# A change to a kernel

A Trainium2 kernel in raw Bass. Each change is traced through the code before it is run; then its result is given, and at the end why.

## The inputs

The reference program's inputs, by name, type and shape:

~~~text
x: float32 [16, 64, 256]
ctx_512: float32 [16, 64, 64]
L0_xattn_Wq: float32 [2048, 256]
L0_xattn_w_kc_q: float32 [16, 128, 192]
L0_xattn_w_kc_kv: float32 [16, 128, 64]
L0_xattn_W_qr: float32 [16, 192, 64]
L0_xattn_W_kr: float32 [16, 64, 64]
L0_xattn_Wo: float32 [256, 2048]
L0_ffn_router_w: float32 [16, 256]
L0_ffn_expert_bias: float32 [16]
L0_ffn_gate_proj: float32 [16, 256, 224]
L0_ffn_up_proj: float32 [16, 256, 224]
L0_ffn_down_proj: float32 [16, 224, 256]
~~~

## The kernel

This version passes the check below. Parts that the changes do not touch are left out, as marked.

~~~python
import math
from contextlib import ExitStack
import numpy as np
import concourse.bass as bass
from concourse import mybir
F32 = mybir.dt.float32
F16 = mybir.dt.float16
I32 = mybir.dt.int32
U32 = mybir.dt.uint32
ALU = mybir.AluOpType
ACT = mybir.ActivationFunctionType
AX = mybir.AxisListType
P = 128
B, S, D = 16, 64, 256
L, DC = 64, 64
H, K, CQ, R = 16, 128, 192, 64
E, F, TOPK = 16, 224, 4
T = B * S // P
IC = D // P
FH = F // 2
NP = H // 2
EPS = 1e-5
HALVES = (slice(0, 64), slice(64, 128))
XR = D + E + 1
CAP = B * S + P
ROWS = E * CAP
PH = 8
SEEN = 5
NT = (B * S * TOPK + PH * P - E) // P + E
UN = 8
NA = 4
BEHIND = 2
XB = 3
SURE = B * S * TOPK // P // UN
NG = -(-(NT + 1) // UN)
NOWHERE = 8192
C_IDN, C_ROPE_C, C_ROPE_S, C_HALF, C_IOTA, C_STEP, C_UPTO, C_G, C_GP, C_FLOOR, C_BASE, C_TRC, C_TRI, C_END = (
    int(v) for v in np.cumsum([0, P, DC, DC, 2, E, E * T, E * E, 1, 1, E, E, E, P]))
def build(nc, x, ctxd, const, wqrp, wkrb, kcqT_a, kcqp_b, wq, kckv, woT, rwT, bias, wgu, wd, out):
    with ExitStack() as es:
        def sb(name, shape, dt=F32):
            return es.enter_context(nc.sbuf_tensor(name, shape, dt))
        def sem(name):
            return es.enter_context(nc.semaphore(name))
        X = sb("X", [P, T, D])
        XNF = sb("XNF", [P, UN * XR])
        XN = XNF[:, 0:T * D].rearrange("p (t i) -> p t i", t=T)
        XNT = sb("XNT", [P, IC, T * P])
        KVD = sb("KVD", [P, B, DC])
        CN = sb("CN", [P, C_END])
        IDN = CN[:, C_IDN:C_IDN + P]
        RC = CN[:, C_ROPE_C:C_ROPE_C + DC]
        RS = CN[:, C_ROPE_S:C_ROPE_S + DC]
        HALF = CN[:, C_HALF:C_HALF + 2]
        IOTA = CN[:, C_IOTA:C_IOTA + E]
        STEP = CN[:, C_STEP:C_STEP + E * T].rearrange("p (e t) -> p e t", e=E)
        UPTO = CN[:, C_UPTO:C_UPTO + E * E].rearrange("p (e f) -> p e f", e=E)
        GCOL = CN[:, C_G:C_G + 1]
        GROW = CN[:, C_GP:C_GP + 1]
        FLOOR = CN[:, C_FLOOR:C_FLOOR + E]
        BASE = CN[:, C_BASE:C_BASE + E]
        TRC = CN[:, C_TRC:C_TRC + E]
        KR = sb("KR", [P, B, DC])
        KVT = sb("KVT", [P, B, L])
        QREG = sb("QREG", [P, H * CQ])
        WQR = QREG[:, NP * CQ:].rearrange("p (q c) -> p q c", q=NP)
        WKR = sb("WKR", [P, NP, P])
        WORK = sb("WORK", [P, 2 * H * K])
        KCA = WORK[:, 0:H * K].rearrange("p (h k) -> p h k", h=H)
        KCB = WORK[:, H * K:H * K + NP * K].rearrange("p (q k) -> p q k", q=NP)
        KT1 = WORK[:, H * K + NP * K:].rearrange("p (b d) -> p b d", d=DC)
        STAGE = sb("STAGE", [P, 2 * H * D])
        WQ = STAGE[:, 0:H * D].rearrange("p (h i) -> p h i", h=H)
        WO = STAGE[:, H * D:].rearrange("p (h i) -> p h i", h=H)
        WD = STAGE[0:FH, :].rearrange("p (e c i) -> p e c i", e=E, c=2)
        KCKV = sb("KCKV", [P, H, DC])
        CA = sb("CA", [P, H, DC])
        CB = sb("CB", [P, NP, 2, DC])
        EK = sb("EK", [P, H, DC])
        M = sb("M", [P, IC, H, DC])
        N = sb("N", [P, NP, D])
        GQ = QREG[:, 0:NP * P].rearrange("p (q n) -> p q n", q=NP)
        PR = WORK[:, 0:1024].rearrange("p (b q l) -> p b q l", b=2, q=NP)
        PT = WORK[:, 1024:2048].rearrange("p (b n) -> p b n", b=2)
        CT = WORK[:, 2048:3072].rearrange("p (q n) -> p q n", q=NP)
        NM = sb("NM", [P, 2, NP])
        SM = sb("SM", [P, 2, NP])
        RI = sb("RI", [P, 2, NP])
        ST6 = sb("ST6", [P, T, 6])
        MV = sb("MV", [P, T, 2])
        VE = sb("VE", [P, T])
        RSTD = sb("RSTD", [P, T])
# ... lines 93 to 96 left out
        MH = sb("MH", [P, 1])
        XE = sb("XE", [P, XB, XR])
        PADR = sb("PADR", [P, XR])
        XN2C = sb("XN2C", [P, IC, P])
        RW = sb("RW", [P, IC, E])
        BI = sb("BI", [P, E])
        LG = sb("LG", [P, E])
# ... lines 104 to 109 left out
        NAT = sb("NAT", [P, TOPK])
        S4 = sb("S4", [P, 1])
        R4 = sb("R4", [P, 1])
        OH = sb("OH", [P, TOPK, E])
        OW = sb("OW", [P, TOPK, E])
        OR = sb("OR", [P, TOPK, E])
        MT = sb("MT", [P, E], F16)
        TRI = sb("TRI", [P, P], F16)
        ONES = sb("ONES", [P, P], F16)
        RUN = sb("RUN", [P, E])
        RK = sb("RK", [P, E])
        PLACE = sb("PLACE", [P, XB, TOPK], I32)
        CMP = sb("CMP", [P, E, T])
        TE = sb("TE", [P, E])
        TR = sb("TR", [P, E])
        CUM = sb("CUM", [P, E, E])
        CS = sb("CS", [P, E])
        CI = sb("CI", [P, E])
        FL = sb("FL", [P, 3, E])
        EG = sb("EG", [P, 3])
        QE = sb("QE", [P, E])
        DQ = sb("DQ", [P, E])
        EXPG = sb("EXPG", [P, 1])
        NEXT = sb("NEXT", [P, 1])
        FROM = sb("FROM", [P, 1])
        BACK = sb("BACK", [P, P])
        MASK = sb("MASK", [P, P])
        DUMMY = sb("DUMMY", [P, 1])
        TAB = sb("TAB", [1, P], I32)
        TABR = sb("TABR", [1, P], I32)
        DIFF = sb("DIFF", [1, P])
        TABN = sb("TABN", [1, P], I32)
        IDX = sb("IDX", [P, UN], U32)
        XG = XNF[:, :].rearrange("p (u i) -> p u i", u=UN)
        XGT = XNT[:, 0, 0:2 * IC * P].rearrange("p (t c n) -> p t c n", t=2, c=IC)
        YW = WORK[:, 0:UN * D].rearrange("p (u i) -> p u i", u=UN)
        WC = sb("WC", [P, UN])
        ZERO = sb("ZERO", [P, D])
        WGU = sb("WGU", [P, E, IC, 2 * F])
        SG = WORK[:, 3072:3072 + 2 * F].rearrange("p (b f) -> p b f", b=2)
        AC = WORK[:, 3584:3584 + 2 * F].rearrange("p (b f) -> p b f", b=2)
        ACT_T = CA[0:FH, :, :].rearrange("p h d -> p (h d)")[:, 0:4 * P].rearrange("p (b c n) -> p b c n", b=2, c=2)
        bank = [es.enter_context(nc.psum_tensor(f"bank{i}", [P, 512], F32)) for i in range(8)]
        ld = {n: sem(f"ld_{n}") for n in ("x0", "x1", "kv", "const", "qr0", "qr1", "kc0", "kc1", "wq0", "wq1", "wq2", "wq3",
                                          "kckv", "wo0", "wo1", "router", "wgu", "wd")}
        setup = sem("setup")
        ln_stats, ln_aggr, ln_eps, ln_rstd, ln_done = (sem(n) for n in ("ln_stats", "ln_aggr", "ln_eps", "ln_rstd", "ln_done"))
        ropa, ropc = sem("rope_products"), sem("rope_done")
# ... lines 158 to 165 left out
        rcp_done, norm_done = sem("rcp_done"), sem("norm_done")
        pt_done, pt_evac = sem("pt_done"), sem("pt_evac")
        ctx_done, ctx_evac = sem("ctx_done"), sem("ctx_evac")
        out_done, x1_done = sem("out_done"), sem("x1_done")
        l2_stats, l2_aggr, l2_eps, l2_rstd, l2_done = (sem(n) for n in ("l2_stats", "l2_aggr", "l2_eps", "l2_rstd", "l2_done"))
        xt2_done, xt2_evac = sem("xt2_done"), sem("xt2_evac")
        rk_read, place_done, tok_done = sem("rk_read"), sem("place_done"), sem("tok_done")
        sent = [sem(f"sent{k}") for k in range(XB)]
        padded, mask_ready, floored = sem("padded"), sem("mask_ready"), sem("floored")
        warm, news_step, news_ready = sem("silu_table"), sem("news_step"), sem("news_ready")
        lg_done, lg_read, rt = sem("lg_done"), sem("lg_read"), sem("router_step")
        top_exp, xtra, wt_done = sem("top_exp"), sem("weights_step"), sem("weights_done")
        casts, mt_done, rk_done, rk = sem("casts"), sem("mt_done"), sem("rk_done"), sem("rank_step")
        tb, tab_done, tab_ready = sem("table_step"), sem("tab_done"), sem("tab_ready")
        x1_stored = sem("x1_stored")
        idx_ready, gathered = sem("idx_ready"), [sem(f"gathered{k}") for k in range(UN)]
        xg_done, xg_evac = sem("xg_done"), sem("xg_evac")
        scaled, added = sem("scaled"), [sem(f"added{k}") for k in range(NA)]
        gu_done, silu_done, act_done = sem("gu_done"), sem("silu_done"), sem("act_done")
        at_done, at_evac = sem("at_done"), sem("at_evac")
        y_done, wc_done = sem("y_done"), sem("wc_done")
        rows = nc.dram_tensor("rows", (ROWS + P, XR), F32, kind="Internal").ap()
        def nth_gather(q, j):
            return 16 * (q + j // UN + 1)
        def nth_add(q, j):
            return 16 * (UN // NA * q + j // NA + 1)
        def no_tile(t):
            return isinstance(t, int) and not 0 <= t < T
        def outside(g):
            return isinstance(g, int) and g < 0
        def first_rows(engine, g, n):
            _, e = nc.values_load_multi_w_load_instructions(
                TABR[0:1, bass.ds(g, n)], engines=(engine,), min_val=0, max_val=ROWS,
                skip_runtime_bounds_check_because="the table is made of minima with the number of rows")
            return list(e)
        def experts(engine, g, n, least=0, most=E - 1):
            _, e = nc.values_load_multi_w_load_instructions(
                TAB[0:1, bass.ds(g, n)], engines=(engine,), min_val=least, max_val=most,
                skip_runtime_bounds_check_because="the table is made of minima with E - 1 and of a count of tiles")
            return list(e)
        def tiles_used(engine):
            return experts(engine, P - 1, 1, B * S * TOPK // P, NT)[0]
        def positive(n):
            return not isinstance(n, int) or n > 0
        def news(engine, g, n):
            _, w = nc.values_load_multi_w_load_instructions(
                TABN[0:1, bass.ds(g, n)], engines=(engine,), min_val=0, max_val=16,
                skip_runtime_bounds_check_because="the table is made of comparisons, times 16")
            return [v & 16 for v in w]
        block = es.enter_context(nc.Block())
        @block.sync
        def _(sp):
            def part(dst, src, g, n):
                h = slice(n * g, n * g + n)
                return sp.dma_start(dst[:, h, :], src[:, h, :])
            for g in range(2):
                part(WQR, wqrp, g, 4).then_inc(ld[f"qr{g}"], 16)
            for g in range(2):
                part(KCA, kcqT_a, g, 8).then_inc(ld[f"kc{g}"], 16)
                part(KCB, kcqp_b, g, 4).then_inc(ld[f"kc{g}"], 16)
            for g in range(4):
                part(WQ, wq, g, 4).then_inc(ld[f"wq{g}"], 16)
            sp.dma_start(KCKV[:, :, :], kckv).then_inc(ld["kckv"], 16)
            for g in range(2):
                part(WO, woT, g, 8).then_inc(ld[f"wo{g}"], 16)
            sp.dma_start(RW[:, :, :], rwT).then_inc(ld["router"], 16)
            sp.dma_start(BI[:, :], bias).then_inc(ld["router"], 16)
            sp.wait_ge(setup, 5)
            sp.dma_start(rows[0:ROWS, :].rearrange("(e c) i -> c e i", c=CAP)[0:P, :, :],
                         PADR[:, :].unsqueeze(1).to_broadcast([P, E, XR])).then_inc(padded, 16)
            sp.dma_start(rows[ROWS:ROWS + P, :], PADR[:, :]).then_inc(padded, 16)
            sp.dma_start(WGU[:, :, :, :], wgu).then_inc(ld["wgu"], 16)
            sp.wait_ge(m_done, 4)
            sp.wait_ge(n_done, 4)
            sp.dma_start(WD, wd).then_inc(ld["wd"], 16)
            def store(t):
                sp.wait_ge(x1_done, t + 1)
                sp.dma_start(out[t * P:(t + 1) * P, :], X[:, t, :]).then_inc(x1_stored, 16)
            def scattered(n):
                for k in range(XB):
                    sp.wait_ge(sent[k], 16 * TOPK * len(range(k, n, XB)))
            def load(q, j, row):
                g = UN * q + j
                k = j % UN
                if positive(g - UN + 1):
                    sp.wait_ge(xg_done, g - UN + 1)
                    sp.wait_ge(wc_done, g - UN + 1)
                    sp.wait_ge(idx_ready, g - UN + 1)
                sp.dma_start(XG[:, k, :], rows[bass.ds(row, P), :]).then_inc(gathered[k], 16)
            def steps(q, ks):
                for k, row in zip(ks, first_rows(mybir.EngineType.SP, UN * q + ks[0] + 1, len(ks))):
                    load(q, k + 1, row)
# ... lines 258 to 262 left out
            store(T - 1)
            sp.wait_ge(tab_ready, 4)
            used = tiles_used(mybir.EngineType.SP)
            row = first_rows(mybir.EngineType.SP, PH, 1)[0]
            scattered(T)
            load(PH // UN, 0, row)
            with sp.Fori(PH // UN, SURE) as q:
                steps(q, range(UN))
            with sp.Fori(SURE, NG) as q:
                with sp.If(used > UN * q):
                    for k in range(UN):
                        with sp.If(used > UN * q + k):
                            steps(q, (k,))
            for n in range(UN * SURE, NT + 1):
                with sp.If(used == n):
                    for g in range(n - NA, n):
                        sp.wait_ge(added[g % NA], nth_add(0, g))
        @block.gpsimd
        def _(gp):
            gp.memset(ZERO[:, :], 0.0).then_inc(setup, 1)
            gp.memset(MH[:, :], -0.5).then_inc(setup, 1)
            gp.memset(CB[:, :, :, :], 0.0).then_inc(cb_zero, 1)
            gp.memset(NAT[:, :], math.e).then_inc(setup, 1)
            gp.memset(PADR[:, 0:D + E], 0.0).then_inc(setup, 1)
            gp.memset(PADR[:, D + E:XR], float(NOWHERE)).then_inc(setup, 1)
            gp.wait_ge(setup, 2)
            for u in range(2):
                gp.wait_ge(ln_eps, u + 1)
                h = slice(T // 2 * u, T // 2 * (u + 1))
                gp.tensor_tensor(RSTD[:, h], VE[:, h], MH[:, :].to_broadcast([P, T // 2]), ALU.pow).then_inc(ln_rstd, 1)
            gp.wait_ge(ld["kv"], 16)
            gp.wait_ge(ld["const"], 16)
            hd = DC // 2
            for lo in (0, hd):
                src = hd - lo
                gp.tensor_tensor(KT1[:, :, lo:lo + hd], KVD[:, :, src:src + hd],
                                 RS[:, lo:lo + hd].unsqueeze(1).to_broadcast([P, B, hd]), ALU.mult).then_inc(ropa, 1)
            gp.wait_ge(ropc, 1)
            def rstd2(t):
                if no_tile(t):
                    return
                gp.wait_ge(l2_eps, t + 1)
                gp.tensor_tensor(RSTD2[:, :], VE2[:, :], MH[:, :], ALU.pow).then_inc(l2_rstd, 1)
            def top(t):
                if no_tile(t):
                    return
                gp.wait_ge(setup, 5)
                gp.wait_ge(rt, 6 * t + 2)
                if positive(t):
                    gp.wait_ge(xtra, 4 * t)
                gp.tensor_tensor(X4[:, :], NAT[:, :], D4[:, :], ALU.pow).then_inc(top_exp, 1)
            def place(t, ks=range(TOPK)):
                if no_tile(t):
                    return
                if t == 0:
                    gp.wait_ge(padded, 32)
                gp.wait_ge(l2_done, t + 1)
                gp.wait_ge(wt_done, t + 1)
                gp.wait_ge(place_done, t + 1)
                for k in ks:
                    gp.indirect_dma_start(out=rows, out_offset=bass.IndirectOffsetOnAxis(ap=PLACE[:, t % XB, k:k + 1], axis=0),
                                          in_=XE[:, t % XB, :], in_offset=None).then_inc(sent[t % XB], 16)
            for i in range(1, T):
                top(i - 2)
                rstd2(i - 1)
                place(i - 2)
            top(T - 2)
            rstd2(T - 1)
            place(T - 2, range(0, TOPK // 2))
            top(T - 1)
            place(T - 2, range(TOPK // 2, TOPK))
            place(T - 1)
            gp.wait_ge(x1_stored, 16 * T)
            def met(*waits):
                waits = [(s, n if isinstance(n, int) else gp.to_reg(n)) for s, n in waits if positive(n)]
                gp.wait_ge(x1_stored, 16 * T)
                for s, n in waits:
                    gp.wait_ge(s, n)
            def add(q, k, new):
                g = UN * q + k
                met((scaled, g + 1), (idx_ready, g + 1), (added[k % NA], nth_add(q, k - NA)),
                    *((added[(k - i) % NA], nth_add(q, k - i) - 16 + new) for i in range(1, NA) if not outside(g - i)))
                gp.indirect_dma_start(out=out, out_offset=bass.IndirectOffsetOnAxis(ap=IDX[:, k:k + 1], axis=0),
                                      in_=YW[:, k, :], in_offset=None, bounds_check=B * S - 1, oob_is_err=False,
                                      compute_op=ALU.add).then_inc(added[k % NA], 16)
            for k in range(PH):
                add(0, k, 16)
            gp.wait_ge(tab_ready, 4)
            gp.wait_ge(news_ready, 1)
            used = tiles_used(mybir.EngineType.Pool)
            def steps(q, ks):
                for k, new in zip(ks, news(mybir.EngineType.Pool, UN * q + ks[0], len(ks))):
                    add(q, k, new)
            with gp.Fori(PH // UN, SURE) as q:
                steps(q, range(UN))
            with gp.Fori(SURE, NG) as q:
                with gp.If(used > UN * q):
                    for k in range(UN):
                        with gp.If(used > UN * q + k):
                            steps(q, (k,))
        @block.scalar
        def _(act):
            def evac(dst, src):
                return act.activation(dst, src, ACT.Copy)
            def part(dst, src, g, n):
                h = slice(n * g, n * g + n)
                return act.dma_start(dst[:, h, :], src[:, h, :])
            for g in range(2):
                part(WKR, wkrb, g, 4).then_inc(ld[f"qr{g}"], 16)
            for g in range(2):
                part(X, x, g, 4).then_inc(ld[f"x{g}"], 16)
            act.dma_start(CN[:, :], const).then_inc(ld["const"], 16)
            act.dma_start(KVD[:, :, :], ctxd).then_inc(ld["kv"], 16)
            def rotated(g):
                act.wait_ge(c_done, g + 1)
                evac(CA[:, 4 * g:4 * g + 4, :], bank[g][:, 0:256].rearrange("p (h d) -> p h d", h=4)).then_inc(c_evac, 1)
                act.wait_ge(cb_zero, 1)
                for u, lo in enumerate(HALVES):
                    evac(CB[lo, 2 * g:2 * g + 2, u, :],
                         bank[g][lo, 2 * P:2 * P + 2 * DC].rearrange("p (q d) -> p q d", q=2)).then_inc(c_evac, 1)
            def compressed(g):
                act.wait_ge(ek_done, g + 1)
                evac(EK[:, 4 * g:4 * g + 4, :],
                     bank[4 + g][:, 0:256].rearrange("p (h d) -> p h d", h=4)).then_inc(ek_evac, 1)
            def absorbed(g):
                act.wait_ge(m_done, g + 1)
                evac(M[:, :, 4 * g:4 * g + 4, :],
                     bank[g][:, :].rearrange("p (c h d) -> p c h d", c=IC, h=4)).then_inc(m_evac, 1)
            def inputs(g):
                act.wait_ge(xt_done, g + 1)
                evac(XNT[:, :, 2 * g * P:(2 * g + 2) * P],
                     bank[4 + g][:, :].rearrange("p (c n) -> p c n", c=IC)).then_inc(xt_evac, 1)
# ... lines 395 to 398 left out
            for g in range(4):
                absorbed(g)
                inputs(g)
            act.wait_ge(setup, 2)
            def queries(t, g):
                if no_tile(t):
                    return
                act.wait_ge(g_done, 2 * t + g + 1)
                if positive(t):
                    act.wait_ge(s_done, 2 * t)
                evac(GQ[:, 4 * g:4 * g + 4, :], bank[g][:, :].rearrange("p (q n) -> p q n", q=4)).then_inc(g_evac, 1)
            def exp(t, b):
                if no_tile(t):
                    return
                act.wait_ge(max_done, 2 * t + b + 1)
                if positive(t):
                    act.wait_ge(pt_done, 2 * t + b - 1)
                for q in range(NP):
                    to = q if b == 0 else q ^ 1
                    act.activation(PR[:, b, to, :], bank[2 + b][:, q * L:(q + 1) * L], ACT.Exp, bias=NM[:, b, q:q + 1],
                                   accum_out=SM[:, b, to:to + 1]).then_inc(exp_done, 1)
            def pt(t, b):
                if no_tile(t):
                    return
                act.wait_ge(pt_done, 2 * t + b + 1)
                if positive(t):
                    act.wait_ge(ctx_done, 2 * t)
                evac(PT[:, b, :], bank[2 + b][:, :]).then_inc(pt_evac, 1)
# ... lines 427 to 436 left out
            def xt2(t):
                if no_tile(t):
                    return
                act.wait_ge(xt2_done, t + 1)
                if positive(t):
                    act.wait_ge(lg_done, t)
                evac(XN2C[:, :, :], bank[7][:, 0:D].rearrange("p (c n) -> p c n", c=IC)).then_inc(xt2_evac, 1)
            def step(i):
# ... lines 445 to 448 left out
                if i == T - 1:
                    act.wait_ge(setup, 5)
                    act.activation(DUMMY[:, :], PADR[:, 0:1], ACT.Silu).then_inc(warm, 1)
                queries(i + 1, 0)
                pt(i, 1)
# ... lines 454 to 459 left out
            for i in range(T):
                step(i)
            def index(q, j):
                g = UN * q + j
                if outside(g):
                    return
                act.wait_ge(gathered[j % UN], nth_gather(q, j))
                n = nth_add(q, j - UN)
                if positive(n):
                    act.wait_ge(added[j % NA], n)
                if isinstance(g, int) and g < PH:
                    act.activation(IDX[:, j % UN:j % UN + 1], XG[:, j % UN, D + E:XR], ACT.Copy).then_inc(idx_ready, 1)
                    return
                act.activation(IDX[:, j % UN:j % UN + 1], MASK[:, bass.ds(g, 1)], ACT.Identity,
                               bias=XG[:, j % UN, D + E:XR]).then_inc(idx_ready, 1)
            def rows_t(q, j):
                g = UN * q + j
                if outside(g):
                    return
                act.wait_ge(xg_done, g + 1)
                if positive(g - 1):
                    act.wait_ge(gu_done, g - 1)
                evac(XGT[:, j % 2, :, :], bank[0][:, 0:IC * P].rearrange("p (c n) -> p c n", c=IC)).then_inc(xg_evac, 1)
            def silu(q, j):
                g = UN * q + j
                if outside(g):
                    return
                act.wait_ge(gu_done, g + 1)
                if positive(g - 1):
                    act.wait_ge(act_done, g - 1)
                act.activation(SG[:, j % 2, :], bank[2 + j % 2][:, 0:F], ACT.Silu).then_inc(silu_done, 1)
            def act_t(q, j):
                g = UN * q + j
                if outside(g):
                    return
                act.wait_ge(at_done, g + 1)
                if positive(g - 1):
                    act.wait_ge(y_done, g - 1)
                evac(ACT_T[:, j % 2, :, :], bank[1][0:FH, 0:2 * P].rearrange("p (c n) -> p c n", c=2)).then_inc(at_evac, 1)
            def steps(q, ks):
                for k in ks:
                    rows_t(q, k + 1)
                    index(q, k + 1)
                    silu(q, k)
                    act_t(q, k - 1)
            def tail(q, k):
                act_t(q, k - 1)
# ... lines 507 to 513 left out
            for k in range(1, PH - 1):
                steps(0, (k,))
            act.wait_ge(tab_ready, 4)
            act.wait_ge(mask_ready, 1)
            steps(0, (PH - 1,))
            used = tiles_used(mybir.EngineType.Activation)
            with act.Fori(PH // UN, SURE) as q:
                steps(q, range(UN))
            with act.Fori(SURE, NG) as q:
                with act.If(used >= UN * q):
                    for k in range(UN):
                        with act.If(used > UN * q + k):
                            steps(q, (k,))
                        with act.If(used == UN * q + k):
                            tail(q, k)
        @block.vector
        def _(dve):
            def output_weights(j):
                dve.wait_ge(n_done, j + 1)
                dve.tensor_copy(N[:, 2 * j:2 * j + 2, :],
                                bank[(6, 7, 4, 5)[j]][:, :].rearrange("p (h o) -> p h o", h=2)).then_inc(n_evac, 1)
            for u in range(2):
                half = range(T // 2 * u, T // 2 * (u + 1))
                dve.wait_ge(ld[f"x{u}"], 16)
                for t in half:
# ... lines 539 to 543 left out
                dve.tensor_scalar(VE[:, half.start:half.stop], MV[:, half.start:half.stop, 1], EPS, None,
                                  ALU.add).then_inc(ln_eps, 1)
            def normalize(u):
                dve.wait_ge(ln_rstd, u + 1)
                for t in range(T // 2 * u, T // 2 * (u + 1)):
                    dve.tensor_scalar(XN[:, t, :], X[:, t, :], MV[:, t, 0:1], RSTD[:, t:t + 1],
                                      ALU.subtract, ALU.mult).then_inc(ln_done, 1)
            normalize(0)
            dve.wait_ge(ld["kv"], 16)
            dve.wait_ge(ld["const"], 16)
            dve.tensor_tensor(KR[:, :, :], KVD[:, :, :], RC[:, :].unsqueeze(1).to_broadcast([P, B, DC]),
                              ALU.mult).then_inc(ropa, 1)
            dve.wait_ge(ropa, 3)
            dve.tensor_tensor(KR[:, :, :], KR[:, :, :], KT1[:, :, :], ALU.add).then_inc(ropc, 1)
            normalize(1)
            dve.wait_ge(kvt_done, 1)
            for v in range(2):
                dve.tensor_copy(KVT[:, :, :].rearrange("p (c v) l -> p v c l", v=2)[:, v, :, :],
                                bank[4 + v][:, :].rearrange("p (c l) -> p c l", c=B // 2)).then_inc(kvt_evac, 1)
            dve.wait_ge(setup, 2)
            def maximum(t, b):
                if no_tile(t):
                    return
                dve.wait_ge(s_done, 2 * t + b + 1)
                dve.tensor_reduce(NM[:, b, :], bank[2 + b][:, :].rearrange("p (q l) -> p q l", q=NP), AX.X, ALU.max,
                                  negate=True).then_inc(max_done, 1)
            def norm(t, b):
                if no_tile(t):
                    return
                u = 2 * t + b
                dve.wait_ge(exp_done, NP * (u + 1))
                dve.reciprocal(RI[:, b, :], SM[:, b, :]).then_inc(rcp_done, 1)
                dve.wait_ge(rcp_done, u + 1)
                dve.tensor_tensor(PR[:, b, :, :], PR[:, b, :, :], RI[:, b, :].unsqueeze(2).to_broadcast([P, NP, L]),
                                  ALU.mult).then_inc(norm_done, 1)
            def wait_alone(s, n):
                dve.wait_ge(setup, 2)
                dve.wait_ge(s, n)
            def residual(t):
# ... lines 583 to 626 left out
            def weights_scale(t):
                r = 6 * t
                dve.wait_ge(top_exp, t + 1)
                dve.tensor_reduce(S4[:, :], X4[:, :], AX.X, ALU.add).then_inc(xtra, 1)
                dve.wait_ge(xtra, 4 * t + 1)
                dve.reciprocal(R4[:, :], S4[:, :]).then_inc(rt, 1)
                dve.wait_ge(rt, r + 6)
                dve.tensor_scalar(W4[:, :], X4[:, :], R4[:, :], None, ALU.mult).then_inc(xtra, 1)
            def weights_place(t):
                dve.wait_ge(xtra, 4 * t + 2)
                dve.tensor_tensor(OW[:, :, :], OH[:, :, :], W4[:, :].unsqueeze(2).to_broadcast([P, TOPK, E]),
                                  ALU.mult).then_inc(xtra, 1)
            def weights_sum(t):
                dve.wait_ge(xtra, 4 * t + 3)
                dve.tensor_reduce(XE[:, t % XB, D:D + E], OW[:, :, :].rearrange("p k e -> p e k"), AX.X, ALU.add).then_inc(wt_done, 1)
                dve.sem_inc(xtra, 1)
            def weights(t):
                if no_tile(t):
                    return
                weights_scale(t)
                weights_place(t)
                weights_sum(t)
            def tally(t):
# ... lines 650 to 657 left out
                dve.wait_ge(rk, 2 * t + 1)
                dve.tensor_tensor(RUN[:, :], bank[6][:, D + P + E:D + P + 2 * E], RUN[:, :], ALU.add).then_inc(rk_read, 1)
                dve.tensor_tensor(OR[:, :, :], OH[:, :, :], RK[:, :].unsqueeze(1).to_broadcast([P, TOPK, E]),
                                  ALU.mult).then_inc(rk, 1)
                dve.wait_ge(rk, 2 * t + 2)
                if t >= XB:
                    dve.wait_ge(sent[t % XB], 16 * TOPK * (t // XB))
                with nc.allow_low_precision(reason="a sum of one whole number and of zeros is exact"):
                    dve.tensor_reduce(PLACE[:, t % XB, :], OR[:, :, :], AX.X, ALU.add).then_inc(place_done, 1)
                if t == SEEN - 1:
                    dve.wait_ge(rk_read, t + 1)
                    dve.tensor_tensor(RUN[:, :], RUN[:, :], FLOOR, ALU.max).then_inc(floored, 1)
            def step(i, first=False):
                maximum(i, 0)
                maximum(i, 1)
# ... lines 673 to 686 left out
            for k in range(XB):
                dve.tensor_scalar(XE[:, k, D + E:XR], GCOL, float(k * P), None, ALU.add).then_inc(casts, 1)
            dve.wait_ge(casts, 4 + XB)
            for i in range(T):
                step(i, first=(i == 0))
            def weight(q, j, e):
                g = UN * q + j
                if outside(g):
                    return
                dve.wait_ge(gathered[j % UN], nth_gather(q, j))
                if positive(g - UN + 1):
                    dve.wait_ge(scaled, g - UN + 1)
                dve.tensor_copy(WC[:, j % UN:j % UN + 1], XG[:, j % UN, bass.ds(D + e, 1)]).then_inc(wc_done, 1)
            def product(q, j):
                g = UN * q + j
                if outside(g):
                    return
                dve.wait_ge(silu_done, g + 1)
                if positive(g - 1):
                    dve.wait_ge(at_done, g - 1)
                dve.tensor_tensor(AC[:, j % 2, :], SG[:, j % 2, :], bank[2 + j % 2][:, F:2 * F], ALU.mult).then_inc(act_done, 1)
            def weigh(q, j):
                g = UN * q + j
                if outside(g):
                    return
                dve.wait_ge(y_done, g + 1)
                dve.wait_ge(wc_done, g + 1)
                if positive(nth_add(q, j - UN)):
                    dve.wait_ge(added[j % NA], nth_add(q, j - UN))
                dve.tensor_scalar(YW[:, j % UN, :], bank[4 + j % 2][:, 0:D], WC[:, j % UN:j % UN + 1], None,
                                  ALU.mult).then_inc(scaled, 1)
            def steps(q, ks):
                e = experts(mybir.EngineType.DVE, UN * q + ks[0] + 1, len(ks))
                for k in ks:
                    weight(q, k + 1, e[k - ks[0]])
                    product(q, k)
                    weigh(q, k - BEHIND)
            def tail(q, k):
                weigh(q, k - 2)
                weigh(q, k - 1)
            def tiles_of_experts():
                dve.wait_ge(rk_read, T)
                dve.tensor_tensor(CMP[:, :, :], RUN[:, :].unsqueeze(2).to_broadcast([P, E, T]), STEP, ALU.is_gt).then_inc(tb, 1)
                dve.wait_ge(tb, 1)
                dve.tensor_reduce(TE[:, :], CMP[:, :, :], AX.X, ALU.add).then_inc(tb, 1)
                dve.wait_ge(tb, 2)
                dve.tensor_tensor(CUM[:, :, :], TE[:, :].unsqueeze(1).to_broadcast([P, E, E]), UPTO, ALU.mult).then_inc(tb, 1)
                dve.scalar_tensor_tensor(TR[:, :], TE[:, :], -float(P), TRC, ALU.mult, ALU.add).then_inc(tb, 1)
                dve.scalar_tensor_tensor(QE[:, :], RUN[:, :], -float(P), STEP[:, :, 0], ALU.add, ALU.max).then_inc(tb, 1)
                dve.wait_ge(tb, 5)
                dve.tensor_reduce(CS[:, :], CUM[:, :, :], AX.X, ALU.add).then_inc(tb, 1)
                dve.tensor_tensor(DQ[:, 0:E - 1], QE[:, 1:E], QE[:, 0:E - 1], ALU.subtract).then_inc(tb, 1)
                dve.wait_ge(tb, 6)
                dve.tensor_tensor(CI[:, :], CS[:, :], BASE, ALU.add).then_inc(tb, 1)
            def first_rows_of_tiles():
                dve.wait_ge(tb, 8)
                dve.scalar_tensor_tensor(FL[:, 1, :], CI[:, :], GCOL, TR[:, :], ALU.is_le, ALU.mult).then_inc(tb, 1)
                dve.scalar_tensor_tensor(FL[:, 2, :], CI[:, :], GCOL, DQ[:, :], ALU.is_le, ALU.mult).then_inc(tb, 1)
                dve.tensor_scalar(FL[:, 0, :], CI[:, :], GCOL, None, ALU.is_le).then_inc(tb, 1)
                dve.tensor_copy(TAB[:, P - 1:P], CI[0:1, E - 1:E]).then_inc(tab_ready, 1)
                dve.tensor_copy(TAB[:, 0:PH], IOTA[0:1, 0:PH]).then_inc(tab_ready, 1)
                dve.wait_ge(tb, 11)
                dve.tensor_reduce(EG[:, :], FL[:, :, :], AX.X, ALU.add).then_inc(tb, 1)
                dve.wait_ge(tb, 12)
                dve.tensor_scalar(NEXT[:, :], EG[:, 1:2], GROW, float(ROWS), ALU.add, ALU.min).then_inc(tb, 1)
                dve.tensor_scalar(EXPG[:, :], EG[:, 0:1], float(E - 1), None, ALU.min).then_inc(tb, 1)
                dve.wait_ge(tb, 13)
                dve.scalar_tensor_tensor(FROM[:, :], EG[:, 2:3], QE[:, 0:1], NEXT[:, :], ALU.add, ALU.min).then_inc(tb, 1)
                dve.wait_ge(tb, 15)
                dve.tensor_tensor(BACK[:, :], NEXT[:, :].to_broadcast([P, P]), FROM[:, :].to_broadcast([P, P]),
                                  ALU.subtract).then_inc(tb, 1)
            def tables():
                dve.wait_ge(tab_done, 1)
                dve.tensor_copy(TABR[:, :], bank[7][0:1, P:2 * P]).then_inc(tab_ready, 1)
                dve.tensor_copy(TAB[:, PH:P - 1], bank[7][0:1, PH:P - 1]).then_inc(tab_ready, 1)
                dve.wait_ge(tab_ready, 4)
                dve.tensor_tensor(DIFF[:, 1:P - 1], TAB[:, 1:P - 1], TAB[:, 0:P - 2], ALU.not_equal).then_inc(news_step, 1)
                dve.wait_ge(news_step, 1)
                dve.tensor_scalar(TABN[:, 1:P - 1], DIFF[:, 1:P - 1], 16.0, None, ALU.mult).then_inc(news_ready, 1)
                dve.wait_ge(tab_done, 2)
                dve.tensor_scalar(MASK[:, :], bank[6][:, 0:P], GCOL, float(NOWHERE), ALU.is_gt, ALU.mult).then_inc(mask_ready, 1)
            for k in range(3):
                weight(0, k, k)
            router(T - 2)
            weights(T - 2)
            residual(T - 1)
            norm2(T - 1)
            tally(T - 2)
# ... lines 775 to 801 left out
            with dve.Fori(PH // UN, SURE) as q:
                steps(q, range(UN))
            with dve.Fori(SURE, NG) as q:
                with dve.If(used >= UN * q):
                    for k in range(UN):
                        with dve.If(used > UN * q + k):
                            steps(q, (k,))
                        with dve.If(used == UN * q + k):
                            tail(q, k)
        @block.tensor
        def _(pe):
            def rotated(g):
                pe.wait_ge(ld[f"qr{g // 2}"], 32)
                for q in range(2 * g, 2 * g + 2):
                    o = (q % 2) * P
                    for u in HALVES:
                        pe.matmul(bank[g][u, o:o + P], WQR[:, q, u], WKR[:, q, :], start=True, stop=True)
                    o = 2 * P + (q % 2) * DC
                    for u in HALVES:
                        last = pe.matmul(bank[g][u, o:o + DC], WQR[:, q, P:CQ], WKR[:, q, u], start=True, stop=True)
                last.then_inc(c_done, 1)
            def compressed(g):
                pe.wait_ge(ld[f"kc{g // 2}"], 32)
                pe.wait_ge(c_evac, 3 * g + 3)
                for q in range(2 * g, 2 * g + 2):
                    o = (q % 2) * P
                    for v in range(2):
# ... lines 829 to 831 left out
                        for u in HALVES:
                            last = pe.matmul(bank[4 + g][u, to], KCA[:, 2 * q + v, u], CA[:, 2 * q + v, :],
                                             start=False, stop=True)
                last.then_inc(ek_done, 1)
            def absorbed(g):
                pe.wait_ge(ld[f"wq{g}"], 16)
                pe.wait_ge(ek_evac, g + 1)
                for h in range(4 * g, 4 * g + 4):
                    for c in range(IC):
                        o = (4 * c + h % 4) * DC
                        for u in HALVES:
                            last = pe.matmul(bank[g][u, o:o + DC], WQ[:, h, c * P + u.start:c * P + u.stop], EK[:, h, :],
                                             start=True, stop=True)
                last.then_inc(m_done, 1)
            def inputs(g):
                pe.wait_ge(ld["const"], 16)
                pe.wait_ge(ek_evac, g + 1)
                pe.wait_ge(ln_done, 2 * g + 2)
                for t in (2 * g, 2 * g + 1):
                    for c in range(IC):
                        o = c * 2 * P + (t % 2) * P
                        last = pe.transpose(bank[4 + g][:, o:o + P], XN[:, t, c * P:(c + 1) * P], IDN)
                last.then_inc(xt_done, 1)
            def contexts():
                pe.wait_ge(ropc, 1)
                pe.wait_ge(xt_evac, 2)
                for b in range(B):
                    rows = HALVES[b % 2]
                    for u in HALVES:
                        last = pe.matmul(bank[4 + b % 2][u, (b // 2) * L:(b // 2 + 1) * L], KR[rows, b, :], IDN[rows, rows],
                                         start=True, stop=True)
                last.then_inc(kvt_done, 1)
            def output_weights(j):
                pe.wait_ge(ld["kckv"], 16)
                pe.wait_ge(ld[f"wo{j // 2}"], 16)
                pe.wait_ge(xt_evac, 4)
                pe.wait_ge(kvt_evac, 2)
                for h2 in range(2):
                    for p2 in range(2):
                        h = 4 * j + 2 * p2 + h2
                        last = pe.matmul(bank[(6, 7, 4, 5)[j]][64 * p2:64 * p2 + 64, h2 * D:(h2 + 1) * D], KCKV[:, h, :],
                                         WO[:, h, :], start=True, stop=True)
                last.then_inc(n_done, 1)
# ... lines 875 to 912 left out
            def transposed(t, b):
                if no_tile(t):
                    return
                pe.wait_ge(norm_done, 2 * t + b + 1)
                for j in range(4):
                    last = pe.transpose(bank[2 + b][:, j * P:(j + 1) * P],
                                        PR[:, b, 2 * j:2 * j + 2, :].rearrange("p q l -> p (q l)"), IDN)
                last.then_inc(pt_done, 1)
# ... lines 921 to 945 left out
            def route(t):
                if no_tile(t):
                    return
                pe.wait_ge(l2_done, t + 1)
                if positive(t):
                    pe.wait_ge(lg_read, t)
                for c in range(IC):
                    last = pe.transpose(bank[7][:, c * P:(c + 1) * P], XE[:, t % XB, c * P:(c + 1) * P], IDN)
                last.then_inc(xt2_done, 1)
            def logits(t):
                if no_tile(t):
                    return
                pe.wait_ge(xt2_evac, t + 1)
                if not positive(t):
                    pe.wait_ge(ld["router"], 32)
                for c in range(IC):
                    last = pe.matmul(bank[7][:, D:D + E], XN2C[:, c, :], RW[:, c, :], start=(c == 0), stop=(c == IC - 1))
                last.then_inc(lg_done, 1)
            def ranks(t):
                if no_tile(t):
                    return
                pe.wait_ge(mt_done, t + 1)
                if positive(t):
                    pe.wait_ge(rk_read, t)
                pe.matmul(bank[6][:, D + P:D + P + E], TRI[:, :], MT[:, :], start=True, stop=True)
                pe.matmul(bank[6][:, D + P + E:D + P + 2 * E], ONES[:, :], MT[:, :], start=True, stop=True).then_inc(rk_done, 1)
# ... lines 972 to 1003 left out
            def tables():
                pe.wait_ge(lg_read, T)
                pe.wait_ge(rk_read, T)
                pe.wait_ge(tb, 15)
                pe.matmul(bank[7][0:1, 0:P], EXPG[:, :], IDN, start=True, stop=True)
                pe.matmul(bank[7][0:1, P:2 * P], FROM[:, :], IDN, start=True, stop=True).then_inc(tab_done, 1)
                pe.wait_ge(tb, 16)
                pe.matmul(bank[6][:, 0:P], BACK[:, :], IDN, start=True, stop=True).then_inc(tab_done, 1)
# ... lines 1012 to 1057 left out
            def steps(q, ks):
                e = experts(mybir.EngineType.PE, UN * q + ks[0] - BEHIND, len(ks) + BEHIND)
                for k in ks:
                    turn(q, k + 1)
                    gate_up(q, k, e[k - ks[0] + BEHIND])
                    turn_act(q, k - 1)
                    down(q, k - BEHIND, e[k - ks[0]])
            def tail(q, k):
                e = experts(mybir.EngineType.PE, UN * q + k - BEHIND, BEHIND)
                turn_act(q, k - 1)
                down(q, k - 2, e[0])
                down(q, k - 1, e[1])
            def fore(k):
                turn(0, k + 1)
                gate_up(0, k, k)
            def aft(k):
                turn_act(0, k - 1)
                down(0, k - BEHIND, k - BEHIND)
# ... lines 1076 to 1114 left out
_OUT = ((B, S, D), "float32")
def kernel(**inputs):
# ... lines 1117 to 1119 left out
    def w(name):
        return a["L0_xattn_" + name]
    def f(name):
        return a["L0_ffn_" + name]
# ... lines 1124 to 1133 left out
    const = np.concatenate([np.eye(P, dtype=np.float32), np.concatenate([cos, cos]), np.concatenate([sin, sin]),
                            np.repeat(np.eye(2, dtype=np.float32), P // 2, axis=0),
                            np.tile(np.arange(E, dtype=np.float32), (P, 1)),
                            np.tile((np.arange(E)[:, None] * CAP + np.arange(T) * P).astype(np.float32).reshape(1, E * T), (P, 1)),
                            np.tile(upto.reshape(1, E * E), (P, 1)),
                            np.arange(P, dtype=np.float32).reshape(P, 1), P * (np.arange(P, dtype=np.float32) - (PH - 1)).reshape(P, 1), np.tile(phase, (P, 1)), ahead], axis=1)
# ... lines 1140 to 1161 left out
    args = [nc.dram_tensor(k, v.shape, mybir.dt.from_np(v.dtype), kind="ExternalInput").ap() for k, v in arrays.items()]
    res = nc.dram_tensor("out", (B * S, D), F32, kind="ExternalOutput").ap()
# ... lines 1164 to 1167 left out
~~~

## The check

Each version is built for the chip and then run in the instruction-level simulator with its race detector on. The run must end, and the outputs must be finite and agree with the reference within bounds. A version can fail by a data race, a semaphore race, a deadlock, NaN or inf, wrong values, a read of memory that it has not written, or a refusal by the build. The simulator fills memory that was never written with NaN and refuses most reads of bytes that still belong to an earlier tile.

## Change 1, to the kernel above

~~~diff
--- before.py
+++ after.py
@@ -28,10 +28,10 @@
 SEEN = 5
 NT = (B * S * TOPK + PH * P - E) // P + E
 UN = 8
-NA = 4
 BEHIND = 2
 XB = 3
 SURE = B * S * TOPK // P // UN
+CH = 4
 NG = -(-(NT + 1) // UN)
 NOWHERE = 8192
 C_IDN, C_ROPE_C, C_ROPE_S, C_HALF, C_IOTA, C_STEP, C_UPTO, C_G, C_GP, C_FLOOR, C_BASE, C_TRC, C_TRI, C_END = (
@@ -137,14 +137,14 @@
         DUMMY = sb("DUMMY", [P, 1])
         TAB = sb("TAB", [1, P], I32)
         TABR = sb("TABR", [1, P], I32)
-        DIFF = sb("DIFF", [1, P])
-        TABN = sb("TABN", [1, P], I32)
         IDX = sb("IDX", [P, UN], U32)
         XG = XNF[:, :].rearrange("p (u i) -> p u i", u=UN)
         XGT = XNT[:, 0, 0:2 * IC * P].rearrange("p (t c n) -> p t c n", t=2, c=IC)
         YW = WORK[:, 0:UN * D].rearrange("p (u i) -> p u i", u=UN)
         WC = sb("WC", [P, UN])
         ZERO = sb("ZERO", [P, D])
+        SUMA = M[:, :, :, :].rearrange("p c h d -> p (c h d)").rearrange("p (c i) -> p c i", c=CH)
+        SUMB = N[:, :, :].rearrange("p q i -> p (q i)").rearrange("p (c i) -> p c i", c=CH)
         WGU = sb("WGU", [P, E, IC, 2 * F])
         SG = WORK[:, 3072:3072 + 2 * F].rearrange("p (b f) -> p b f", b=2)
         AC = WORK[:, 3584:3584 + 2 * F].rearrange("p (b f) -> p b f", b=2)
@@ -172,23 +172,25 @@
         rk_read, place_done, tok_done = sem("rk_read"), sem("place_done"), sem("tok_done")
         sent = [sem(f"sent{k}") for k in range(XB)]
         padded, mask_ready, floored = sem("padded"), sem("mask_ready"), sem("floored")
-        warm, news_step, news_ready = sem("silu_table"), sem("news_step"), sem("news_ready")
+        part_in = [[sem(f"part{a}{c}") for c in range(CH)] for a in range(2)]
+        summed, warm = sem("summed"), sem("silu_table")
         lg_done, lg_read, rt = sem("lg_done"), sem("lg_read"), sem("router_step")
         top_exp, xtra, wt_done = sem("top_exp"), sem("weights_step"), sem("weights_done")
         casts, mt_done, rk_done, rk = sem("casts"), sem("mt_done"), sem("rk_done"), sem("rank_step")
         tb, tab_done, tab_ready = sem("table_step"), sem("tab_done"), sem("tab_ready")
-        x1_stored = sem("x1_stored")
+        x1_stored, zeroed = sem("x1_stored"), sem("zeroed")
         idx_ready, gathered = sem("idx_ready"), [sem(f"gathered{k}") for k in range(UN)]
         xg_done, xg_evac = sem("xg_done"), sem("xg_evac")
-        scaled, added = sem("scaled"), [sem(f"added{k}") for k in range(NA)]
+        scaled, added, merged = sem("scaled"), [sem("added_even"), sem("added_odd")], sem("merged")
         gu_done, silu_done, act_done = sem("gu_done"), sem("silu_done"), sem("act_done")
         at_done, at_evac = sem("at_done"), sem("at_evac")
         y_done, wc_done = sem("y_done"), sem("wc_done")
         rows = nc.dram_tensor("rows", (ROWS + P, XR), F32, kind="Internal").ap()
+        odd = nc.dram_tensor("odd", (B * S, D), F32, kind="Internal").ap()
         def nth_gather(q, j):
             return 16 * (q + j // UN + 1)
         def nth_add(q, j):
-            return 16 * (UN // NA * q + j // NA + 1)
+            return 16 * (UN // 2 * q + j // 2 + 1)
         def no_tile(t):
             return isinstance(t, int) and not 0 <= t < T
         def outside(g):
@@ -207,11 +209,8 @@
             return experts(engine, P - 1, 1, B * S * TOPK // P, NT)[0]
         def positive(n):
             return not isinstance(n, int) or n > 0
-        def news(engine, g, n):
-            _, w = nc.values_load_multi_w_load_instructions(
-                TABN[0:1, bass.ds(g, n)], engines=(engine,), min_val=0, max_val=16,
-                skip_runtime_bounds_check_because="the table is made of comparisons, times 16")
-            return [v & 16 for v in w]
+        def chunk(acc, c):
+            return acc.rearrange("(p t) i -> p (t i)", p=P).rearrange("p (c i) -> p c i", c=CH)[:, c, :]
         block = es.enter_context(nc.Block())
         @block.sync
         def _(sp):
@@ -238,6 +237,8 @@
             sp.wait_ge(m_done, 4)
             sp.wait_ge(n_done, 4)
             sp.dma_start(WD, wd).then_inc(ld["wd"], 16)
+            sp.wait_ge(setup, 2)
+            sp.dma_start(odd.rearrange("(t p) i -> p t i", p=P), ZERO[:, :].unsqueeze(1).to_broadcast([P, T, D])).then_inc(zeroed, 16)
             def store(t):
                 sp.wait_ge(x1_done, t + 1)
                 sp.dma_start(out[t * P:(t + 1) * P, :], X[:, t, :]).then_inc(x1_stored, 16)
@@ -273,10 +274,18 @@
                     for k in range(UN):
                         with sp.If(used > UN * q + k):
                             steps(q, (k,))
-            for n in range(UN * SURE, NT + 1):
-                with sp.If(used == n):
-                    for g in range(n - NA, n):
-                        sp.wait_ge(added[g % NA], nth_add(0, g))
+            def closed(a):
+                for n in range(UN * SURE, NT + 1):
+                    with sp.If(used == n):
+                        last = n - 1 - (n - 1 - a) % 2
+                        sp.wait_ge(added[a], nth_add(0, last))
+            closed(1)
+            for c in range(CH):
+                sp.dma_start(SUMB[:, c, :], chunk(odd, c)).then_inc(part_in[1][c], 16)
+            for c in range(0, CH, 2):
+                sp.wait_ge(summed, c + 1)
+                sp.dma_start(chunk(out, c), SUMA[:, c, :]).then_inc(merged, 16)
+            sp.wait_ge(merged, 16 * CH)
         @block.gpsimd
         def _(gp):
             gp.memset(ZERO[:, :], 0.0).then_inc(setup, 1)
@@ -333,33 +342,33 @@
             place(T - 2, range(TOPK // 2, TOPK))
             place(T - 1)
             gp.wait_ge(x1_stored, 16 * T)
+            gp.wait_ge(zeroed, 16)
             def met(*waits):
                 waits = [(s, n if isinstance(n, int) else gp.to_reg(n)) for s, n in waits if positive(n)]
-                gp.wait_ge(x1_stored, 16 * T)
+                gp.wait_ge(zeroed, 16)
                 for s, n in waits:
                     gp.wait_ge(s, n)
-            def add(q, k, new):
-                g = UN * q + k
-                met((scaled, g + 1), (idx_ready, g + 1), (added[k % NA], nth_add(q, k - NA)),
-                    *((added[(k - i) % NA], nth_add(q, k - i) - 16 + new) for i in range(1, NA) if not outside(g - i)))
-                gp.indirect_dma_start(out=out, out_offset=bass.IndirectOffsetOnAxis(ap=IDX[:, k:k + 1], axis=0),
-                                      in_=YW[:, k, :], in_offset=None, bounds_check=B * S - 1, oob_is_err=False,
-                                      compute_op=ALU.add).then_inc(added[k % NA], 16)
+            def add(q, j):
+                g = UN * q + j
+                if outside(g):
+                    return
+                met((scaled, g + 1), (idx_ready, g + 1), (added[j % 2], nth_add(q, j - 2)))
+                gp.indirect_dma_start(out=out if j % 2 == 0 else odd,
+                                      out_offset=bass.IndirectOffsetOnAxis(ap=IDX[:, j % UN:j % UN + 1], axis=0),
+                                      in_=YW[:, j % UN, :], in_offset=None, bounds_check=B * S - 1, oob_is_err=False,
+                                      compute_op=ALU.add).then_inc(added[j % 2], 16)
             for k in range(PH):
-                add(0, k, 16)
+                add(0, k)
             gp.wait_ge(tab_ready, 4)
-            gp.wait_ge(news_ready, 1)
             used = tiles_used(mybir.EngineType.Pool)
-            def steps(q, ks):
-                for k, new in zip(ks, news(mybir.EngineType.Pool, UN * q + ks[0], len(ks))):
-                    add(q, k, new)
             with gp.Fori(PH // UN, SURE) as q:
-                steps(q, range(UN))
+                for k in range(UN):
+                    add(q, k)
             with gp.Fori(SURE, NG) as q:
                 with gp.If(used > UN * q):
                     for k in range(UN):
                         with gp.If(used > UN * q + k):
-                            steps(q, (k,))
+                            add(q, k)
         @block.scalar
         def _(act):
             def evac(dst, src):
@@ -466,7 +475,7 @@
                 act.wait_ge(gathered[j % UN], nth_gather(q, j))
                 n = nth_add(q, j - UN)
                 if positive(n):
-                    act.wait_ge(added[j % NA], n)
+                    act.wait_ge(added[j % 2], n)
                 if isinstance(g, int) and g < PH:
                     act.activation(IDX[:, j % UN:j % UN + 1], XG[:, j % UN, D + E:XR], ACT.Copy).then_inc(idx_ready, 1)
                     return
@@ -526,6 +535,14 @@
                             steps(q, (k,))
                         with act.If(used == UN * q + k):
                             tail(q, k)
+            for n in range(UN * SURE, NT + 1):
+                with act.If(used == n):
+                    act.wait_ge(added[0], nth_add(0, n - 1 - (n - 1) % 2))
+            for c in range(CH):
+                act.dma_start(SUMA[:, c, :], chunk(out, c)).then_inc(part_in[0][c], 16)
+            for c in range(1, CH, 2):
+                act.wait_ge(summed, c + 1)
+                act.dma_start(chunk(out, c), SUMA[:, c, :]).then_inc(merged, 16)
         @block.vector
         def _(dve):
             def output_weights(j):
@@ -712,7 +729,7 @@
                 dve.wait_ge(y_done, g + 1)
                 dve.wait_ge(wc_done, g + 1)
                 if positive(nth_add(q, j - UN)):
-                    dve.wait_ge(added[j % NA], nth_add(q, j - UN))
+                    dve.wait_ge(added[j % 2], nth_add(q, j - UN))
                 dve.tensor_scalar(YW[:, j % UN, :], bank[4 + j % 2][:, 0:D], WC[:, j % UN:j % UN + 1], None,
                                   ALU.mult).then_inc(scaled, 1)
             def steps(q, ks):
@@ -760,9 +777,6 @@
                 dve.tensor_copy(TABR[:, :], bank[7][0:1, P:2 * P]).then_inc(tab_ready, 1)
                 dve.tensor_copy(TAB[:, PH:P - 1], bank[7][0:1, PH:P - 1]).then_inc(tab_ready, 1)
                 dve.wait_ge(tab_ready, 4)
-                dve.tensor_tensor(DIFF[:, 1:P - 1], TAB[:, 1:P - 1], TAB[:, 0:P - 2], ALU.not_equal).then_inc(news_step, 1)
-                dve.wait_ge(news_step, 1)
-                dve.tensor_scalar(TABN[:, 1:P - 1], DIFF[:, 1:P - 1], 16.0, None, ALU.mult).then_inc(news_ready, 1)
                 dve.wait_ge(tab_done, 2)
                 dve.tensor_scalar(MASK[:, :], bank[6][:, 0:P], GCOL, float(NOWHERE), ALU.is_gt, ALU.mult).then_inc(mask_ready, 1)
             for k in range(3):
@@ -808,6 +822,10 @@
                             steps(q, (k,))
                         with dve.If(used == UN * q + k):
                             tail(q, k)
+            for c in range(CH):
+                for a in range(2):
+                    dve.wait_ge(part_in[a][c], 16)
+                dve.tensor_tensor(SUMA[:, c, :], SUMA[:, c, :], SUMB[:, c, :], ALU.add).then_inc(summed, 1)
         @block.tensor
         def _(pe):
             def rotated(g):
~~~

### Trace

1. The hunks in order.
- Constants: NA goes, CH = 4 comes.
- Buffers: DIFF and TABN go. SUMA is a view of M, SUMB a view of N.
- Semaphores: `part_in` (8), `summed`, `zeroed`, `merged` are new. `added` shrinks from 4 to 2, `news_step` and `news_ready` go.
- DRAM: `odd` (1024, 256). `nth_add` counts by parity, `news` becomes `chunk`.
- SP: zeroes `odd`; at the end waits for odd adds, loads SUMB, stores chunks 0 and 2, waits `merged`.
- Pool: `add` alternates between `out` and `odd`, waiting only for its own parity.
- ACT: `index` waits by parity; the end loads SUMA and stores chunks 1 and 3.
- DVE: `weigh` waits by parity, DIFF and TABN writes go, four sums come at the end.

2. Shapes. M holds IC*H*DC = 2*16*64 = 2048 floats per partition, so four chunks of 512. N holds NP*D = 8*256 = 2048, also four of 512. `chunk` views 1024 rows as 128 partitions of 8*256 = 2048, cut in four. Chunk c names rows 8p+2c and 8p+2c+1, so chunks are disjoint and `out` and `odd` use the same mapping. Dim 0 stays the partition in SBUF. No SBUF is added. The printed semaphores come to roughly a hundred plus the left-out lines, and the net growth is 7 against the 256 on the core, of which some are reserved.

3. Is `odd` written before it is added to? SP issues `sp.dma_start(odd.rearrange("(t p) i -> p t i", p=P), ZERO[:, :]...)`, covering T*P = 1024 rows of 256. ZERO comes from Pool's first memset, and SP has already passed `sp.wait_ge(setup, 5)`, the total of all five increments. Before any add Pool runs `gp.wait_ge(zeroed, 16)`, and one DMA brings exactly 16. The source repeats and the destination does not, which the Trainium skill permits. The DMA has about 1024 short runs, far below the per-engine descriptor limit.

4. Did the removal inside `met` drop the order of even adds after X1's stores? `met` no longer waits x1_stored, but the line `gp.wait_ge(x1_stored, 16 * T)` stays before `gp.wait_ge(zeroed, 16)`. Eight stores give 128, so the wait needs all of them. Every later add on Pool inherits it.

5. Add counts by hand. g=0: nth_add(0,-2) = 16*(-1+1) = 0, skipped. g=1: -1//2 = -1, again 0. g=2 waits added[0] >= 16, g=7 waits added[1] >= 16*(2+1) = 48, which is adds 1, 3, 5. In the loop with q=1, k=0 the value is 16*(4-1+1) = 64, adds 0, 2, 4, 6. k=1 gives 64 on the odd one, adds 1, 3, 5, 7. At q=3, k=7: 16*(12+2+1) = 240, the fifteen odd adds up to 29, right for g=31. Each add waits for the full total of its own semaphore, so partial completions of two DMAs never mix.

6. Can two accumulates in flight touch the same bytes? Neighbours g and g+1 go to different DRAM tensors. Adds g and g+2 are ordered by completion as in step 5. The skill's warning about an accumulate losing another write is met by that wait. This order no longer depends on whether the expert changed, so removing `news` loses nothing.

7. Slot reuse. `index(q, 8)` waits nth_add(q,0) = 16*(4q+1) on added[0], which includes add 8q, the last user of IDX slot 0. `index(1,7)`: (7-8)//2 = -1, value 64 on added[1], so add 7 is in. `weigh(1,-2)`, g=6: -10//2 = -5, value 0, correct because slot 6 had no earlier user. `weigh(1,-1)` gives 0 too. `weigh(1,0)` gives 16 and covers add 0. `weigh(3,5)`, g=29: nth_add(3,-3) = 16*(12-2+1) = 176, eleven odd adds, ending at 21 = 29-8. YW and IDX are safe.

8. Does a cycle arise at the start? ACT's index of g=8 waits add 0, and add 0 waits `scaled` 1, `idx_ready` 1, x1_stored and zeroed. SP issues the zero DMA before its stores and before waiting for the table, and that DMA needs only the memsets. The zeroing depends on no add. The removed `news_ready` has no waiter left in the printed code, and Pool still waits `tab_ready` 4 before `tiles_used`.

9. The end waits. SURE = 4096//128//8 = 4. NT = 5104//128 + 16 = 39 + 16 = 55, NG = 7, so n runs 32..55, and q=6, k=7 serves the tail at 55. For n=32, a=1: last = 31-(30%2) = 31, value 256, sixteen odd adds. n=33, a=1: 32-1 = 31, 256. n=33, a=0: 32, value 272, seventeen even adds. n=55: a=0 gives 54 and 448; a=1 gives 53 and 432. All equal the final totals and can be reached. `used` is bounded to 32..55, so one If is always taken.

10. Are M and N dead when SUMA and SUMB are loaded? PE reads them in attention (the bodies are partly left out), and PE's matmuls finish in program order. The last adds follow `scaled`, which follows `y_done` from PE's late matmuls. ACT filled M and DVE filled N, and PE's waits on m_evac and n_evac precede those. Thus ACT's wait on added[0] covers M, SP's wait on added[1] covers N. Any alias of M or N in the left-out buffer lines is not visible.

11. The merge. ACT loads all four chunks of `out` after even adds are complete; SP loads `odd` after its own. Each load has its own `part_in`, reaching 16 once. DVE waits for both, adds in place over identical fp32 patterns in SBUF, all 128 partitions, and increments `summed`. SP stores chunk 0 at summed 1 and chunk 2 at 3; ACT stores 1 at 2 and 3 at 4. Does storing chunk 0 race with ACT's loads of chunks 1 to 3? Their rows differ (step 2), though the address spans interleave. The same chunk's load was waited for by DVE before the sum.

12. Completion. `merged` receives four times 16 and SP waits 64, the full total, so shared increments cannot satisfy it early. Neither ACT's nor SP's stores wait for one another, leaving no cycle. Values: `out` carries X1 plus the even tiles, `odd` carries zero plus the odd tiles, so the sum differs from the old result only in fp32 rounding order. Masked rows still go out of bounds and are dropped by `bounds_check`.

13. Weighing. No fault was found in counts, slots, initial data or shapes. The riskiest new access is the write of SUMA and SUMB over M and N together with the read of `out`; `act.wait_ge(added[0], nth_add(0, n - 1 - (n - 1) % 2))` and `closed(1)` close it. Residual risk lies in left-out lines and in interleaved DRAM chunks in flight. The forecast is that the version passes.

Verdict before the run: it passes the check (chance of passing: 88 in 100).

### Result

The version passed the check. It also gave the right result on a Trainium2 chip.

## Why change 1 passed

A near version failed with a data race:

~~~text
RaceCondition: Single-core race (core 0)
READ(TAB) without proper synchronization with prior op WRITE(TAB) which is DVE instruction #300, but this READ is only synchronized with DVE instructions through #297.
Prior Instruction I-2853 : DVE TensorCopy out=[dt.int32@TAB_set+8:[[128, 1], [1, 119]]] in=[dt.float32@bank7_set+8:[[512, 1], [1, 119]]]  update:S[tab_ready]++1
Current Instruction I-2868 : DVE TensorLoad out=[R[DVE_tmp_load_TAB_2867]] in=[dt.int32@TAB_set+8:[[128, 1], [1, 1]]] 
~~~

From that version to this one:

~~~diff
--- before.py
+++ after.py
@@ -777,4 +777,5 @@
                 dve.tensor_copy(TABR[:, :], bank[7][0:1, P:2 * P]).then_inc(tab_ready, 1)
                 dve.tensor_copy(TAB[:, PH:P - 1], bank[7][0:1, PH:P - 1]).then_inc(tab_ready, 1)
+                dve.wait_ge(tab_ready, 4)
                 dve.wait_ge(tab_done, 2)
                 dve.tensor_scalar(MASK[:, :], bank[6][:, 0:P], GCOL, float(NOWHERE), ALU.is_gt, ALU.mult).then_inc(mask_ready, 1)
~~~

The easiest place to break is the DVE's `tables()`. The change deletes the DIFF and TABN instructions that directly followed `dve.wait_ge(tab_ready, 4)`, so the wait looks unused. It still guards the DVE's own later register loads of TAB, made by `experts(mybir.EngineType.DVE, ...)`. TAB and TABR are filled by four DVE copies, each incrementing `tab_ready`, so 4 is the full total.

The near version lacks that line. Its message names the pair: the TensorCopy into TAB (I-2853, DVE instruction #300, 119 elements from `PH` to `P - 1`, updating `tab_ready`) and the DVE TensorLoad of TAB (I-2868), ordered only through #297. The remaining `tab_done` wait concerns PE matmuls, not this copy. The waits of Pool, SP and ACT on `tab_ready` do not order this DVE load.

The deciding rule comes from the message: program order on the DVE does not order its load behind its own earlier write. The Trainium skill's VectorE page agrees for a read after write between two DVE ops. It does not measure a register load.

The new merge holds too. Each parity's adds are chained by completion, `odd` is zeroed before `gp.wait_ge(zeroed, 16)`, and each `part_in` serves one load. The version also ran correctly on a chip. The near version was not run there.

The trace in hindsight. The forecast was right. Steps 5, 6 and 9 carried it: same-parity adds are chained, and the final totals fit each count, for example 448 and 432 at n=55; these recount correctly. The place the near run exposes was not traced: no step asks what orders the DVE's own TAB loads once the DIFF and TABN lines go, and step 8 checks `tab_ready` for Pool only.

Step 8 is false in "that DMA needs only the memsets": SP also passes `sp.wait_ge(m_done, 4)` and `sp.wait_ge(n_done, 4)` first. Neither depends on an add, so no cycle follows.

Step 10 rested on left-out lines for PE's waits on m_evac and n_evac and for aliases of M and N. The pass shows no conflict there.

To carry over. When instructions that followed a semaphore wait are deleted, check which later reads on the same engine, register loads from a table included, still depend on that wait before treating it as theirs alone.
